# A change to a kernel

A Trainium2 kernel in raw Bass. Each change is traced through the code before it is run; then its result is given, and at the end why.

## The inputs

From the reference program:

~~~python
kernel_name = 'mk_flamingo_gated_d1_seqx_r4_4439c9'
~~~

The reference program's inputs, by name, type and shape:

~~~text
x: float32 [4, 512, 512]
ctx_2048: float32 [4, 512, 512]
g_xattn: float32 [1]
g_ffn: float32 [1]
L0_ffn_Wa: float32 [512, 1536]
L0_ffn_Wp: float32 [512, 512]
L0_ffn_w_std: float32 [16]
L0_ffn_w_rec: float32 [16]
~~~

## The kernel

This version passes the check below. Parts that the changes do not touch are left out, as marked.

~~~python
import concourse.bass as bass
from concourse import mybir
from concourse.alu_op_type import AluOpType as ALU
from contextlib import ExitStack
FP32 = mybir.dt.float32
FP32R = mybir.dt.float32r
BF16 = mybir.dt.bfloat16
U16 = mybir.dt.uint16
U32 = mybir.dt.uint32
ACT = mybir.ActivationFunctionType
AX = mybir.AxisListType
B, T, C = 4, 512, 512
H, D, R = 16, 32, 8
DS = D - R
P = 128
PV_ROWS = 64 + D + 1
NT = T // P
NK = C // P
# ... lines 19 to 22 left out
FP8_MAX, ACT_EPS, W_EPS, LN_EPS = 448.0, 1e-4, 1e-6, 1e-5
MAGIC, MIN_NORMAL, EXPONENT_BITS = 1.5 * 2.0 ** 20, 2.0 ** -6, 0x7F80
MAX_UNITS = [[(3, 0)], [(2, 0), (0, 384)], [(1, 0)]]
EXP_UNITS = [[(0, 0)], [(1, 0), (3, 384)], [(2, 0)]]
PROB_COL = [0, 512, 1024, 896]
# ... lines 28 to 41 stand in the diff
    ["Q3", "", "", ""],
    ["K3", "", "", "Y0"],
    ["Y1", "", "", ""],
    ["Y2", "", "", "Y3"],
    ["Y4", "", "", ""],
# ... lines 47 to 58 stand in the diff
    def __call__(self, ins, wait=lambda eng, sem, count: eng.wait_ge(sem, count)):
        self.n += 1
        ins.then_inc(self.sem, 1)
        wait(self.eng, self.sem, self.base + self.n)
    def at(self, base):
        self.base, self.n = base, 0
def flamingo_block(nc, x, ctx, g_xattn, g_ffn, wa, wp, w_std, w_rec, out):
    es = ExitStack()
    with es:
        def sb(name, shape, dt=FP32):
            return es.enter_context(nc.sbuf_tensor(name, shape, dt))
        def pb(name, dt=FP32):
            return es.enter_context(nc.psum_tensor(name, [P, 512], dt))
        def sem(name):
            return es.enter_context(nc.semaphore(name))
# ... lines 74 to 81 left out
        x_all = sb("x_all", [P, 2, NT, C])
        ctx_raw = sb("ctx_raw", [P, NT, C])
        tile_buf = sb("tile_buf", [P, 4, C])
# ... lines 85 to 88 left out
        values = sb("values", [P, T])
        def magic(n, k):
# ... lines 91 to 97 stand in the diff
        gates = sb("gates", [P, 2])
        wsr = sb("wsr", [P, 2, H])
        root_col = sb("root_col", [2 * H, 1])
        wsr_root = sb("wsr_root", [P, 2, H])
        neg_half = sb("neg_half", [P, NT])
# ... lines 103 to 107 left out
        tails = [x_all[:, 1, 1 + 2 * (i // 2), 256 * (i % 2):256 * (i % 2) + 2 * H * R]
                 .rearrange("p (q h e) -> p q h e", q=2, h=H) for i in range(NK)]
        late_raw = qk_hi[:].bitcast(FP32).rearrange("p g w t -> p (g w t)")[:, 0:NF]
# ... lines 111 to 123 stand in the diff
        max_bank = [pb("max_bank0"), pb("max_bank1")]
        exp_bank = [pb("exp_bank0"), pb("exp_bank1")]
        pv_bank = pb("pv_bank")
        turn_bank = pb("turn_bank")
# ... lines 128 to 138 left out
        s_wscaled = sem("s_wscaled")
        s_whi = sem("s_whi")
# ... lines 141 to 150 stand in the diff
        s_xscale = sem("s_xscale")
        s_scaled = sem("s_scaled")
# ... lines 153 to 158 stand in the diff
        s_cross, s_x1 = sem("s_cross"), sem("s_x1")
        s_qk, s_qkhi, s_qklo = sem("s_qk"), sem("s_qkhi"), sem("s_qklo")
# ... lines 161 to 177 left out
        def wait_apart(eng, sem, count):
            if not isinstance(count, int):
# ... lines 180 to 190 stand in the diff
        def first_bank(p):
            return (turn_bank, exp_bank[0])[p % 2]
        block = es.enter_context(nc.Block())
        @block.sync
        def _(sp):
# ... lines 196 to 198 left out
            def load_tiles(n, parity):
                for i in range(NT):
                    sp.dma_start(x_all[:, parity, i, :], x_v[n, i, :, :]).then_inc(s_xload[i], 16)
            def load_ctx(n):
                for i in range(NT):
# ... lines 204 to 208 left out
                    sp.dma_start(dst, src).then_inc(s_ctxload[i], 16)
            def stack(n, u, first=False):
# ... lines 211 to 213 left out
                for dst, w, parts in ((q_stack, 0, (qk_hi, qk_lo, qk_hi)), (k_stack, 1, (qk_hi, qk_hi, qk_lo))):
                    wait_apart(sp, s_qklo, 8 * n + 2 * g + w + 1)
                    for j in range(2):
                        rows = slice(D * (2 * (u % 2) + j), D * (2 * (u % 2) + j) + D)
                        for a, part in enumerate(parts):
                            sp.dma_start(dst[D * a:D * a + D, s, j, :].bitcast(FP32),
                                         part[rows, g % 2, w, :].bitcast(FP32)).then_inc(s_stack[s], 16)
# ... lines 221 to 223 left out
            for k in range(NK):
                sp.dma_start(raw_w[k], wa_v[:, k, :]).then_inc(s_wload[k], 16)
            sp.wait_ge(s_scaled, NT)
            load_ctx(1)
            sp.wait_ge(s_wvlo, NK)
            sp.dma_start(raw_wp, wp.rearrange("(k p) c -> p k c", p=P)).then_inc(s_wload[NK], 16)
            for u in range(SLOTS):
                stack(0, u, first=True)
            def body(b, more, ctx_more):
                if more:
                    for i in range(NT):
                        if isinstance(b, int):
                            dst, src = x_all[:, (b + 1) % 2, i, :], x_v[b + 1, i, :, :]
                        else:
                            dst = x_all[:, bass.ds((b + 1) % 2, 1), i, :]
                            src = x_v[bass.ds(b + 1, 1), i, :, :].rearrange("a p c -> p a c")
                        sp.dma_start(dst, src).then_inc(s_xload[i], 16)
# ... lines 241 to 247 stand in the diff
                        stack(b + 1, u)
                for done in () if late_output(b) else (B - 2, b) if isinstance(b, int) else (b,):
                    for i in range(NT):
                        wait_apart(sp, s_outt, FIRST_OUT + NT * done + i + 1)
                        if isinstance(done, int):
                            dst, src = out_v[done, i, :, :], x_all[:, done % 2, i, :]
                        else:
                            dst = out_v[bass.ds(done, 1), i, :, :].rearrange("a p c -> p a c")
                            src = x_all[:, bass.ds(done % 2, 1), i, :]
                        sp.dma_start(dst, src).then_inc(s_store, 16)
                if not late_output(b):
                    wait_apart(sp, s_store, 16 * NT * b + 16 * NT)
# ... lines 260 to 264 left out
        def _(pool):
            chain = Chain(pool, s_pool)
            pool.memset(neg_half[:], -0.5).then_inc(s_begun, 1)
# ... lines 268 to 276 left out
            pool.memset(k_stack[96:97, :, :, :].bitcast(FP32), 1.0).then_inc(s_const, 1)
            pool.wait_ge(s_const, 3)
# ... lines 279 to 295 stand in the diff
                return scales.unsqueeze(2).broadcast_to([P, NK, P])
            def scale_up(n, k):
                buf = tile_buf[:, k % 4, :]
# ... lines 299 to 304 stand in the diff
                    src, up = buf, x_up[:, k - NT, :]
                pool.tensor_tensor(blocks(buf), blocks(src), spread(up), ALU.mult).then_inc(s_scaled, 1)
            def quantise(n, k):
                buf = tile_buf[:, k % 4, :]
                pool.wait_ge(s_magic, 8 * n + k + 1)
                chain(pool.tensor_tensor(buf, buf, magic(n, k), ALU.add))
                pool.tensor_tensor(buf, buf, magic(n, k), ALU.subtract).then_inc(s_round, 1)
            def zero_future(b, u, j):
# ... lines 313 to 317 left out
                last = pool.affine_select(out=fourth, in_=fourth, compare_op=ALU.is_ge, fill=0.0,
                                          base=0, pattern=[[1, P]], channel_multiplier=-1)
                if j:
                    last.then_inc(s_causal, 1)
            def weight_lo(k):
# ... lines 323 to 325 left out
                hi = w_hi[:, k, :].bitcast(FP32)
# ... lines 327 to 330 left out
                pool.tensor_tensor(qk[:, :, DS:D], tail.rearrange("p q h e -> p (q h) e"),
                                   qk_h[:, :, DS:D], ALU.subtract).then_inc(s_wlo, 1)
            def weight_lo_v(k):
# ... lines 334 to 343 stand in the diff
                chain(pool.tensor_tensor(buf, buf, magic(0, NT + i), ALU.add))
                pool.tensor_tensor(buf, buf, magic(0, NT + i), ALU.subtract).then_inc(s_round, 1)
            inv_std1(0)
# ... lines 347 to 363 stand in the diff
            weight_lo(1)
            inv_std2(0, 0)
            weight_lo(2)
            inv_std2(0, 1)
# ... lines 368 to 400 stand in the diff
            def split_product(dst, l_hi, l_lo, r_hi, r_lo, done):
                for k in range(NK):
                    pe.matmul(dst, l_hi(k), r_hi(k), start=(k == 0), stop=False)
                    pe.matmul(dst, l_hi(k), r_lo(k), start=False, stop=False)
                    last = pe.matmul(dst, l_lo(k), r_hi(k), start=False, stop=(k == NK - 1))
                last.then_inc(done, 1)
            def turn(src, done, bank=turn_bank):
# ... lines 408 to 413 stand in the diff
                return lambda k: t[:, k, lo:lo + n]
            def side(kind, i, n, more, first=False):
                if kind in "WX":
                    k = i + (NT if kind == "X" else 0)
                    pe.wait_ge(s_quant, 8 * n + k + 1)
                    if k:
                        pe.wait_ge(s_tlo, 12 * n + k)
                    turn(tile_buf[:, k % 4, :], s_turn)
                elif kind == "H":
# ... lines 423 to 428 stand in the diff
                    elif not first:
                        pe.wait_ge(s_qklo, 8 * n - 1 + i)
                    pe.wait_ge(s_tlo, NT + 1 + i if first else 12 * n + NT + i + 1)
                    split_product(mm_bank[i % 2][:], rows_of(xt_hi, i), rows_of(xt_lo, i),
                                  cols_of(wt_hi, 0, C), cols_of(wt_lo, 0, C), s_cross)
                elif kind == "V":
                    if i < 2:
                        pe.wait_ge(s_qklo, 1 + i if first else 8 * n + 3 + i)
# ... lines 437 to 440 left out
                else:
                    w, g = (0 if kind in "qQ" else 1), i
                    if g == 0:
                        pe.wait_ge(s_x1, NT * n + 3 + w)
# ... lines 445 to 453 left out
                    at = C * w + P * g
                    split_product(mm_bank[w][:], cols_of(w_hi, at, P), cols_of(w_lo, at, P),
                                  cols_of(xt_hi, 0, T), cols_of(xt_lo, 0, T), s_qk)
            def scores_for_max(n, u, j, k, first=False):
# ... lines 458 to 463 left out
                for i, col in MAX_UNITS[k]:
                    width = P * (i + 1)
                    last = pe.matmul(bank[:, col:col + width], q_stack[0:96, s, j, P * i:P * i + P],
# ... lines 467 to 471 left out
            def scores_t(b, u, j, k):
# ... lines 473 to 478 left out
                for i, col in EXP_UNITS[k]:
                    last = pe.matmul(bank[:, col:col + T - P * i], k_stack[0:97, s, j, P * i:P * i + P],
                                     q_stack[0:97, s, j, P * i:T], start=True, stop=True)
                last.then_inc(s_st, 1)
            def weighted_values(b, u):
# ... lines 484 to 488 left out
                for m in range(NT):
                    for j in range(2):
                        last = pe.matmul(pv_bank[64 * j:64 * j + D + 1, P * m:T], v_aug[:, m, 2 * u + j, :],
# ... lines 492 to 494 left out
            def turn_values(b, u):
                pe.wait_ge(s_pvcopy, 8 * b + u + 1)
                for i in range(NT):
                    last = pe.transpose(pv_bank[:, P * i:P * i + PV_ROWS], values[0:PV_ROWS, P * i:P * i + P],
# ... lines 499 to 506 left out
            def out_half(b, half):
# ... lines 508 to 511 left out
                for k in (2, 3) if second else (0, 1):
# ... lines 513 to 515 left out
                    last = pe.matmul(bank, y_l, wp_hi[:, k, :], start=False, stop=(k == NK - 1))
                if second:
                    last.then_inc(s_wpmm, 1)
# ... lines 519 to 525 left out
            def late_half(half):
                b, i = B - 2, half // 2
                if half % 2 == 0 and i < 2:
                    pe.wait_ge(s_qklo, 8 * (B - 1) + 7 + i)
                elif half % 2 == 0:
                    pe.wait_ge(s_outt, FIRST_OUT + NT * b + i - 1)
# ... lines 532 to 537 stand in the diff
                if kind in "WX":
                    pe.wait_ge(s_quant, p + 1)
                else:
                    pe.wait_ge(s_hn, i + 1)
                if p >= 2:
                    pe.wait_ge(s_tlo, p - 1)
                turn(first_x[:, i, :] if kind == "X" else tile_buf[:, i, :], s_turn, first_bank(p))
                for k in {5: (0,), 6: (1,), 7: (2, 3)}.get(p, ()):
                    side("S", k, 0, True, first=True)
# ... lines 547 to 553 stand in the diff
            pe.wait_ge(s_const, 3)
# ... lines 555 to 560 left out
            side("V", 3, 0, True, first=True)
            for unit in (4, 5):
# ... lines 563 to 572 stand in the diff
                            side(kind, i, b if kind in "VQK" else b + 1, more)
                def max_pair(n, u, pair):
# ... lines 575 to 604 left out
                if more:
                    side("V", 0, n, more)
                weighted_values(b, STEPS - 1)
# ... lines 608 to 613 stand in the diff
                    max_pair(n, 0, 0)
                    side("V", 2, n, more)
                    max_pair(n, 0, 1)
# ... lines 617 to 626 stand in the diff
            act.dma_start(gates[:, 1:2], g_ffn.partition_broadcast(P)).then_inc(s_small, 16)
# ... lines 628 to 633 left out
            def turned_hi(k, n):
                act.wait_ge(s_turn, 12 * n + k + 1)
                dst = (wt_hi if k < NT else xt_hi)[:, :, P * (k % 4):P * (k % 4) + P]
                act.activation(dst, turn_bank[:].rearrange("p (k c) -> p k c", k=NK), ACT.Copy).then_inc(s_thi, 1)
            def scale_down(n, k):
                act.wait_ge(s_round, 8 * n + k + 1)
                for j in range(NK):
                    down = w_down[:, NK * k + j:NK * k + j + 1] if k < NT else x_down[:, k - NT, j:j + 1]
# ... lines 642 to 647 stand in the diff
                        act.wait_ge(s_stack[s], 192 * (2 * n + g // 2))
                act.wait_ge(s_qk, 8 * n + 2 * g + w + 1)
                act.activation(qk_hi[:, g % 2, w, :], mm_bank[w][:], ACT.Copy).then_inc(s_qkhi, 1)
            def side(kind, i, n):
                if kind in "WXH":
                    turned_hi("WXH".index(kind) * NT + i, n)
                elif kind == "V":
                    act.wait_ge(s_v, NT * n + i + 1)
                    act.activation(v_aug[:, i, :, 0:D], mm_bank[i % 2][:].rearrange("p (h d) -> p h d", h=H),
                                   ACT.Copy).then_inc(s_vcopy, 1)
                elif kind in "qkQK":
                    qk_split_hi(0 if kind in "qQ" else 1, i, n)
            def negate_max(n, u):
                s = u % SLOTS
                act.wait_ge(s_mt, 8 * n + u + 1)
                act.activation(neg_max[:], turned_max, ACT.Copy, scale=-1.0).then_inc(s_neg, 1)
# ... lines 664 to 673 left out
            def first_hi(p):
                kind, i = FIRST_TURNS[p]
                act.wait_ge(s_turn, p + 1)
                act.activation((wt_hi if kind == "W" else xt_hi)[:, :, P * i:P * i + P],
                               first_bank(p)[:].rearrange("p (k c) -> p k c", k=NK), ACT.Copy).then_inc(s_thi, 1)
            def first_down(p):
# ... lines 680 to 682 left out
                else:
                    act.wait_ge(s_round, i + 1 if kind == "W" else NT + i)
                for j in range(NK):
                    if kind == "W":
                        part, down = tile_buf[:, i, P * j:P * j + P], w_down[:, NK * i + j:NK * i + j + 1]
                    else:
                        part, down = first_x[:, i, P * j:P * j + P], x_down[:, i, j:j + 1]
                    last = act.activation(part, part, ACT.Copy, scale=down)
                last.then_inc(s_quant, 1)
            def weight_hi(k):
                act.wait_ge(s_wscaled, k + 1)
                raw = raw_w[k]
                act.activation(w_hi[:, k, 0:2 * C].rearrange("p (h e) -> p h e", e=D)[:, :, 0:DS],
                               raw[:, 0:2 * H * DS].rearrange("p (h e) -> p h e", e=DS), ACT.Copy)
                act.activation(w_hi[:, k, 0:2 * C].rearrange("p (h e) -> p h e", e=D)[:, :, DS:D],
# ... lines 698 to 704 stand in the diff
                if p >= NT:
# ... lines 706 to 711 stand in the diff
            qk_split_hi(0, 0, 0, first=True)
            qk_split_hi(1, 0, 0, first=True)
            act.wait_ge(s_wload[NK], 16)
            act.activation(wp_hi[:], raw_wp, ACT.Copy).then_inc(s_whi, 1)
            for i in range(3):
                side("V", i, 0)
# ... lines 718 to 727 stand in the diff
                        scale_down(b + 1, k)
                def exp_pair(u, pair):
                    for unit in (2 * pair, 2 * pair + 1):
                        exponentials(b, u, unit // 3, unit % 3)
                def y_hi(i):
                    act.wait_ge(s_yt, NT * b + i + 1)
# ... lines 734 to 741 stand in the diff
                    if u:
                        copy_values(b, u - 1)
                    exp_pair(u, 0)
                    evacuate(u, 1)
                    exp_pair(u, 1)
                    evacuate(u, 2)
                    exp_pair(u, 2)
                    evacuate(u, 3)
                copy_values(b, STEPS - 1)
                if more:
                    side("V", 0, b + 1)
                    side("V", 1, b + 1)
                for i in range(3):
                    y_hi(i)
                if more:
                    side("V", 2, b + 1)
                    side("V", 3, b + 1)
                y_hi(3)
            per_batch(act, body)
# ... lines 761 to 770 stand in the diff
                                         ctx_raw[:, i, :].rearrange("p (k c) -> p k c", k=NK),
                                         AX.X, ALU.max, apply_absolute_value=True)
                if i == NT - 1:
                    last.then_inc(s_amax, 1)
            def scales(amax, up, down, eps):
                chain(dve.tensor_scalar(down, amax, eps, None, ALU.max))
# ... lines 777 to 785 stand in the diff
                if i == NT - 1:
                    chain(last, wait_apart)
# ... lines 788 to 801 stand in the diff
                if first and i == 0:
                    chain(last)
                else:
                    last.then_inc(s_xscale, 1)
            def rounding(n, k):
                dve.wait_ge(s_scaled, 8 * n + k + 1)
                m = magic(n, k)
                chain(dve.tensor_scalar(m.bitcast(U16), tile_buf[:, k % 4, :].bitcast(U16)[:, 1::2],
                                        EXPONENT_BITS, None, ALU.bitwise_and))
                dve.tensor_scalar(m, m, MIN_NORMAL, MAGIC, ALU.max, ALU.mult).then_inc(s_magic, 1)
            def turned_lo(k, n):
                dve.wait_ge(s_thi, 12 * n + k + 1)
                hi, lo = (wt_hi, wt_lo) if k < NT else (xt_hi, xt_lo)
                cols = slice(P * (k % 4), P * (k % 4) + P)
                dve.tensor_tensor(lo[:, :, cols], turn_bank[:].rearrange("p (k c) -> p k c", k=NK),
                                  hi[:, :, cols].bitcast(FP32), ALU.subtract).then_inc(s_tlo, 1)
            def residual(n, i):
                dve.wait_ge(s_cross, NT * n + i + 1)
                chain(dve.scalar_tensor_tensor(x_tile(n, i), like_x(mm_bank[i % 2][:], n), gates[:, 0:1],
# ... lines 821 to 832 stand in the diff
                                  ALU.subtract).then_inc(s_qklo, 1)
# ... lines 834 to 840 left out
            def maxima(n, u, j, k):
                unit = 3 * j + k
                wait_apart(dve, s_sm, 48 * n + 6 * u + unit + 1)
                for i, col in MAX_UNITS[k]:
                    width = P * (i + 1)
                    last = dve.tensor_tensor_reduce(max_bank[unit % 2][:, col:col + width], max_bank[unit % 2][:, col:col + width],
                                                    causal[:, T - width:T], 1.0, -3.0e38, ALU.add, ALU.max,
                                                    row_max[:, u % 2, NT * j + i:NT * j + i + 1])
                last.then_inc(s_max, 1)
            def normalise(b, u):
# ... lines 851 to 854 left out
                dve.tensor_tensor(y[:, :, 2 * D * u:2 * D * u + 2 * D].rearrange("p i (j d) -> p j i d", j=2),
                                  pv[:, :, :, 0:D], rd.unsqueeze(3).broadcast_to([P, 2, NT, D]),
# ... lines 857 to 863 stand in the diff
                chain(dve.tensor_scalar(m.bitcast(U16), first_x[:, i, :].bitcast(U16)[:, 1::2],
                                        EXPONENT_BITS, None, ALU.bitwise_and))
                return dve.tensor_scalar(m, m, MIN_NORMAL, MAGIC, ALU.max, ALU.mult)
            def first_rounding(i):
                buf = first_x[:, i, :]
                blocks = buf.rearrange("p (k c) -> p k c", k=NK)
# ... lines 870 to 872 left out
                dve.tensor_tensor(buf, buf, magic(0, NT + i), ALU.subtract).then_inc(s_xround, 1)
            def first_lo(p):
                kind, i = FIRST_TURNS[p]
                dve.wait_ge(s_thi, p + 1)
                hi, lo = (wt_hi, wt_lo) if kind == "W" else (xt_hi, xt_lo)
                cols = slice(P * i, P * i + P)
                dve.tensor_tensor(lo[:, :, cols], first_bank(p)[:].rearrange("p (k c) -> p k c", k=NK),
                                  hi[:, :, cols].bitcast(FP32), ALU.subtract).then_inc(s_tlo, 1)
            def weight_chunk(k):
# ... lines 882 to 886 left out
                for q in range(2):
                    dve.tensor_tensor(std[:, q], std[:, q],
                                      wsr_root[:, 0, :].unsqueeze(2).broadcast_to([P, H, DS]), ALU.mult)
                    last = dve.tensor_tensor(low[:, q], low[:, q],
# ... lines 891 to 896 left out
            for i in range(NT):
# ... lines 898 to 922 stand in the diff
                                    ALU.is_gt))
            dve.wait_ge(s_spread, 1)
            chain(dve.tensor_copy(wsr_root[:].rearrange("p q h -> p (q h)"), exp_bank[1][:, 0:2 * H]))
            first_magic(3).then_inc(s_magic, 1)
# ... lines 927 to 934 left out
            residual(0, 1)
# ... lines 936 to 986 stand in the diff
                def output(b, i):
                    dve.wait_ge(s_wpmm, NT * b + i + 1)
# ... lines 989 to 996 stand in the diff
                for u in range(STEPS):
# ... lines 998 to 1014 left out
                def y_lo(i):
# ... lines 1016 to 1033 stand in the diff
    import concourse.bacc as bacc
    from concourse.bass_utils import run_bass_kernel_spmd
# ... lines 1036 to 1045 left out
~~~

## The check

Each version is built for the chip and then run in the instruction-level simulator with its race detector on. The run must end, and the outputs must be finite and agree with the reference within bounds. A version can fail by a data race, a semaphore race, a deadlock, NaN or inf, wrong values, a read of memory that it has not written, or a refusal by the build. The simulator fills memory that was never written with NaN and refuses most reads of bytes that still belong to an earlier tile.

## Change 1, to the kernel above

~~~diff
--- before.py
+++ after.py
@@ -28,14 +28,14 @@
 UNIT_COL = [0, 512, 1024]
 UNIT_LEN = [512, 512, 256]
 FILL = [
-    ["Q2", "", "", "K2"],
-    ["Q3", "W0", "", "W1"],
-    ["K3", "W2", "", "W3"],
-    ["X0", "X1", "S0", ""],
-    ["S1 X2", "X3", "", "S2"],
-    ["S3", "H0", "", "H1"],
-    ["H2", "H3", "", "q0"],
-    ["k0", "", "q1", "k1"],
+    ["Q2", "W0", "", "W1"],
+    ["K2", "W2", "", "W3"],
+    ["Q3", "", "", ""],
+    ["K3", "X0", "", "X1"],
+    ["S0", "X2", "S1", "X3"],
+    ["S2", "H0", "H1", "S3"],
+    ["", "H2", "H3", "A0"],
+    ["q0", "A1", "k0", "q1 k1"],
 ]
 LAST_FILL = [
     ["Q2", "", "", "K2"],
@@ -47,12 +47,15 @@
     ["Y5", "", "", "Y6"],
     ["", "", "", "Y7"],
 ]
-DOWN = {(1, 0): [0], (1, 2): [1], (2, 0): [2], (2, 2): [3],
-        (2, 3): [4], (3, 0): [5], (3, 2): [6], (4, 0): [7]}
-DVE_CHAIN, POOL_CHAIN = 43, 11
-def pieces(u, gap, more):
+DOWN = {(0, 0): [0], (0, 2): [1], (1, 0): [2], (1, 2): [3],
+        (3, 0): [4], (3, 2): [5], (4, 0): [6], (4, 2): [7]}
+LN1 = {(1, 0): [0], (1, 1): [1], (1, 3): [2], (2, 0): [3]}
+LN2 = {(5, 0): [0, 1], (6, 0): [2, 3]}
+DVE_CHAIN, POOL_CHAIN = 40, 14
+def pieces(u, gap, more, ctx_more):
     for name in (FILL if more else LAST_FILL)[u][gap].split():
-        yield name[0], int(name[1])
+        if name[0] != "A" or ctx_more:
+            yield name[0], int(name[1])
 class Chain:
     def __init__(self, eng, sem):
         self.eng, self.sem, self.base, self.n = eng, sem, 0, 0
@@ -91,7 +94,7 @@
             if isinstance(n, int) and n == 0:
                 place = (values if k < NT else x_all[:, 1, 2, :])[:, 256 * (k % 2):256 * (k % 2) + 256]
             else:
-                place = y[:, k % 2, 256:512]
+                place = ctx_raw[:, k % NT, 0:256]
             return place.bitcast(BF16)
         ident = sb("ident", [P, P])
         causal = sb("causal", [P, T], BF16)
@@ -111,13 +114,16 @@
         raw_w = [work[:, 0:NF], work[:, NF:2 * NF], work[:, 2 * NF:3 * NF], late_raw]
         raw_wp = y[:]
         first_x = qk_lo[:].bitcast(FP32).rearrange("p g w t -> p (g w) t")
-        w_amax, w_top = sb("w_amax", [P, NT * NK]), sb("w_top", [P, NT * NK])
+        w_amax = sb("w_amax", [P, NT * NK])
+        w_top = tile_buf[0:NT * NK, 3, P:P + 1]
+        w_top_row = tile_buf[0:NT * NK, 3, 0:P]
         w_up, w_down = sb("w_up", [P, NT * NK]), sb("w_down", [P, NT * NK])
         x_amax = sb("x_amax", [P, NT, NK])
         x_up, x_down = sb("x_up", [P, NT, NK]), sb("x_down", [P, NT, NK])
         bn1, mv1 = sb("bn1", [P, NT, 6]), sb("mv1", [P, NT, 2])
         bn2, mv2 = sb("bn2", [P, NT, 6]), sb("mv2", [P, NT, 2])
         rstd1, rstd2 = sb("rstd1", [P, NT]), sb("rstd2", [P, NT])
+        shift1, shift2 = sb("shift1", [P, NT]), sb("shift2", [P, NT])
         row_max = sb("row_max", [P, 2, 8])
         neg_max = sb("neg_max", [8, P], FP32R)
         rden = sb("rden", [P, 8])
@@ -141,10 +147,13 @@
         s_wlo = sem("s_wlo")
         s_wvlo = sem("s_wvlo")
         s_xround = sem("s_xround")
+        s_xup = sem("s_xup")
         s_xload = [sem(f"s_xload{i}") for i in range(NT)]
         s_ctxload = [sem(f"s_ctxload{i}") for i in range(NT)]
         s_amax = sem("s_amax")
+        s_amaxt = sem("s_amaxt")
         s_top = sem("s_top")
+        s_topt = sem("s_topt")
         s_wscale = sem("s_wscale")
         s_var1, s_rstd1 = sem("s_var1"), sem("s_rstd1")
         s_rstd2 = sem("s_rstd2")
@@ -153,6 +162,7 @@
         s_magic = sem("s_magic")
         s_round = sem("s_round")
         s_quant = sem("s_quant")
+        s_xn = sem("s_xn")
         s_hn = sem("s_hn")
         s_turn = sem("s_turn")
         s_thi, s_tlo = sem("s_thi"), sem("s_tlo")
@@ -180,11 +190,15 @@
                 count = eng.to_reg(count)
                 eng.wait_ge(s_begun, 1)
             eng.wait_ge(sem, count)
-        def per_batch(eng, body, peeled=1):
-            with eng.Fori(0, B - peeled) as b:
-                body(b, True)
-            for b in range(B - peeled, B):
-                body(b, b < B - 1)
+        def per_batch(eng, body):
+            with eng.Fori(0, B - 2) as b:
+                body(b, True, True)
+            body(B - 2, True, False)
+            body(B - 1, False, False)
+        def x_tile(n, i):
+            return x_all[:, n % 2, i, :] if isinstance(n, int) else x_all[:, bass.ds(n % 2, 1), i, :]
+        def like_x(ap, n):
+            return ap if isinstance(n, int) else ap.unsqueeze(1)
         def late_output(b):
             return isinstance(b, int) and b == B - 2
         FIRST_TURNS = [(name[0], int(name[1])) for name in "W0 X0 W1 W2 W3 X1 X2 X3 H0 H1 H2 H3".split()]
@@ -241,7 +255,7 @@
                 for u in range(SLOTS, STEPS):
                     stack(b, u)
                 if ctx_more:
-                    wait_apart(sp, s_scaled, 8 * b + 8 + NT)
+                    wait_apart(sp, s_round, 8 * b + 16)
                     load_ctx(b + 2)
                 if more:
                     for u in range(SLOTS):
@@ -279,17 +293,16 @@
             pool.memset(v_aug[:, :, :, D:D + 1], 1.0)
             pool.memset(half, 0.5)
             chain(pool.memset(ones, 1.0))
-            def top(n):
-                wait_apart(pool, s_amax, n + 1)
-                pool.partition_all_reduce(w_top[:], w_amax[:], P, bass.bass_isa.ReduceOp.max).then_inc(s_top, 1)
-            def inv_std(n, mv, rstd, lo, hi, var_sem, rstd_sem, count):
+            def inv_std(n, mv, rstd, shift, lo, hi, var_sem, rstd_sem, count):
                 wait_apart(pool, var_sem, count)
+                pool.tensor_scalar(shift[:, lo:hi], mv[:, lo:hi, 0], -1.0, None, ALU.mult)
                 chain(pool.tensor_scalar(rstd[:, lo:hi], mv[:, lo:hi, 1], LN_EPS, None, ALU.add))
-                pool.tensor_tensor(rstd[:, lo:hi], rstd[:, lo:hi], neg_half[:, lo:hi], ALU.pow).then_inc(rstd_sem, 1)
+                chain(pool.tensor_tensor(rstd[:, lo:hi], rstd[:, lo:hi], neg_half[:, lo:hi], ALU.pow))
+                pool.tensor_tensor(shift[:, lo:hi], shift[:, lo:hi], rstd[:, lo:hi], ALU.mult).then_inc(rstd_sem, 1)
             def inv_std1(n):
-                inv_std(n, mv1, rstd1, 0, NT, s_var1, s_rstd1, n + 1)
+                inv_std(n, mv1, rstd1, shift1, 0, NT, s_var1, s_rstd1, n + 1)
             def inv_std2(n, pair):
-                inv_std(n, mv2, rstd2, 2 * pair, 2 * pair + 2, s_x1, s_rstd2, NT * n + 2 * pair + 2)
+                inv_std(n, mv2, rstd2, shift2, 2 * pair, 2 * pair + 2, s_x1, s_rstd2, NT * n + 2 * pair + 2)
             def blocks(ap):
                 return ap.rearrange("p (k c) -> p k c", k=NK)
             def spread(scales):
@@ -299,6 +312,8 @@
                 if k < NT:
                     if k == 0:
                         pool.wait_ge(s_wscale, n + 1)
+                    if not (isinstance(n, int) and n == 0):
+                        pool.wait_ge(s_turn, 12 * n - 3 + k)
                     src, up = ctx_raw[:, k, :], w_up[:, NK * k:NK * k + NK]
                 else:
                     pool.wait_ge(s_xscale, NT * n + k - NT + 1)
@@ -334,10 +349,6 @@
                 v0 = 2 * H * DS
                 pool.tensor_tensor(w_lo[:, k, 2 * C:NF], raw_w[k][:, v0:v0 + C],
                                    w_hi[:, k, 2 * C:NF].bitcast(FP32), ALU.subtract).then_inc(s_wvlo, 1)
-            def first_scale_up(i):
-                pool.wait_ge(s_xscale, i)
-                buf = blocks(first_x[:, i, :])
-                pool.tensor_tensor(buf, buf, spread(x_up[:, i, :]), ALU.mult).then_inc(s_scaled, 1)
             def first_round(i):
                 buf = first_x[:, i, :]
                 pool.wait_ge(s_magic, NT + i)
@@ -347,17 +358,13 @@
             pool.wait_ge(s_small, 96)
             chain(pool.tensor_scalar(root_col[:], root_col[:], 1e-8, None, ALU.max))
             pool.tensor_tensor(root_col[:], root_col[:], half, ALU.pow).then_inc(s_root, 1)
-            top(0)
             scale_up(0, 0)
             scale_up(0, 1)
             for k in range(NT):
                 quantise(0, k)
                 if k + 2 < NT:
                     scale_up(0, k + 2)
-            first_scale_up(1)
-            first_scale_up(2)
             first_round(1)
-            first_scale_up(3)
             first_round(2)
             first_round(3)
             weight_lo(0)
@@ -368,33 +375,43 @@
             weight_lo(3)
             for k in (3, 0, 1, 2):
                 weight_lo_v(k)
+            pool.sem_inc(s_round, 1)
+            scale_up(1, 0)
+            scale_up(1, 1)
+            quantise(1, 0)
+            scale_up(1, 2)
+            quantise(1, 1)
+            scale_up(1, 3)
+            quantise(1, 2)
+            quantise(1, 3)
             pool.wait_ge(s_whi, NK + 1)
             pool.tensor_tensor(wp_lo[:], raw_wp, wp_hi[:].bitcast(FP32), ALU.subtract).then_inc(s_wvlo, 1)
-            pool.sem_inc(s_scaled, 1)
-            pool.sem_inc(s_round, 1)
             first = chain.n
-            def body(b, more):
+            def body(b, more, ctx_more):
                 n = b + 1
-                chain.at(first + POOL_CHAIN * b)
-                before = {0: [(top, []), (scale_up, [0]), (scale_up, [1])],
-                          1: [(inv_std1, []), (scale_up, [3]), (quantise, [2])],
-                          2: [(quantise, [4]), (scale_up, [5])],
-                          3: [(scale_up, [7]), (quantise, [6])],
-                          4: [(inv_std2, [0])],
-                          5: [(inv_std2, [1])]}
-                after = {0: [(quantise, [0]), (scale_up, [2]), (quantise, [1])],
-                         1: [(quantise, [3]), (scale_up, [4])],
-                         2: [(quantise, [5]), (scale_up, [6])],
-                         3: [(quantise, [7])]}
+                if more:
+                    chain.at(first + POOL_CHAIN * b)
+                mid = {2: [(scale_up, n, 5)],
+                       3: [(quantise, n, 5), (scale_up, n, 7)]}
+                after = {0: [(inv_std1, n)],
+                         1: [(scale_up, n, 4)],
+                         2: [(quantise, n, 4), (scale_up, n, 6)],
+                         3: [(quantise, n, 6), (quantise, n, 7)],
+                         4: [(inv_std2, n, 0)],
+                         5: [(inv_std2, n, 1)]}
+                if ctx_more:
+                    mid[7] = [(scale_up, n + 1, 0), (scale_up, n + 1, 1)]
+                    after[7] = [(quantise, n + 1, 0), (scale_up, n + 1, 2), (quantise, n + 1, 1),
+                                (scale_up, n + 1, 3), (quantise, n + 1, 2), (quantise, n + 1, 3)]
                 for u in range(STEPS):
-                    for f, a in before.get(u, []) if more else []:
-                        f(n, *a)
                     zero_future(b, u, 0)
+                    for f, *a in mid.get(u, []) if more else []:
+                        f(*a)
                     zero_future(b, u, 1)
-                    for f, a in after.get(u, []) if more else []:
-                        f(n, *a)
-                if more:
-                    assert chain.n == POOL_CHAIN, chain.n
+                    for f, *a in after.get(u, []) if more else []:
+                        f(*a)
+                if ctx_more:
+                    assert chain.n == POOL_CHAIN, ("POOL_CHAIN", chain.n)
             per_batch(pool, body)
         @block.tensor
         def _(pe):
@@ -408,6 +425,15 @@
                 for k in range(NK):
                     last = pe.transpose(bank[:, P * k:P * k + P], src[:, P * k:P * k + P], ident[:])
                 last.then_inc(done, 1)
+            def ctx_turn(i, n):
+                if i == 0:
+                    pe.wait_ge(s_amax, n + 1)
+                    if not (isinstance(n, int) and n == 0):
+                        pe.wait_ge(s_tlo, 12 * n)
+                    pe.transpose(turn_bank[0:NT * NK, 0:P], w_amax[:], ident[:]).then_inc(s_amaxt, 1)
+                else:
+                    pe.wait_ge(s_top, n + 1)
+                    pe.transpose(turn_bank[:, 0:NT * NK], w_top_row, ident[0:NT * NK, 0:NT * NK]).then_inc(s_topt, 1)
             def rows_of(t, i):
                 return lambda k: t[:, k, P * i:P * i + P]
             def cols_of(t, lo, n):
@@ -423,6 +449,8 @@
                     pe.wait_ge(s_hn, NT * n + i + 1)
                     pe.wait_ge(s_tlo, 12 * n + 8 + i)
                     turn(tile_buf[:, i % 4, :], s_turn)
+                elif kind == "A":
+                    ctx_turn(i, n + 1)
                 elif kind == "S":
                     if i >= 2:
                         pe.wait_ge(s_x1, NT * n + i - 1)
@@ -532,6 +560,8 @@
                 out_half(b, half)
             pe.wait_ge(s_cleared, 1)
             pe.wait_ge(s_const, 1)
+            ctx_turn(0, 0)
+            ctx_turn(1, 0)
             pe.wait_ge(s_diag, 1)
             pe.matmul(exp_bank[1][:, 0:2 * H], ones, root_diag, start=True, stop=True).then_inc(s_spread, 1)
             for p, (kind, i) in enumerate(FIRST_TURNS):
@@ -547,7 +577,9 @@
             pe.wait_ge(s_tlo, 12)
             pe.wait_ge(s_wlo, NK)
             side("q", 0, 0, True)
+            ctx_turn(0, 1)
             side("k", 0, 0, True)
+            ctx_turn(1, 1)
             pe.wait_ge(s_wvlo, NK)
             for i in range(3):
                 side("V", i, 0, True, first=True)
@@ -563,10 +595,9 @@
                 scores_for_max(0, 0, 1, unit - 3, first=True)
             pe.wait_ge(s_vcopy, NT)
             side("k", 1, 0, True)
-            pe.wait_ge(s_wvlo, NK + 1)
-            def body(b, more):
+            def body(b, more, ctx_more):
                 def fill(u, gap):
-                    for kind, i in pieces(u, gap, more):
+                    for kind, i in pieces(u, gap, more, ctx_more):
                         if kind == "Y":
                             late_half(i)
                         else:
@@ -608,6 +639,8 @@
                 if more:
                     side("V", 1, n, more)
                 turn_values(b, STEPS - 1)
+                if ctx_more:
+                    pe.wait_ge(s_wscale, n + 2)
                 for i in range(3):
                     turn_y(b, i)
                 if more:
@@ -617,10 +650,11 @@
                     side("V", 3, n, more)
                     max_pair(n, 0, 2)
                 turn_y(b, 3)
+                pe.wait_ge(s_wvlo, NK + 1)
                 if not late_output(b):
                     for i in range(NT):
                         out_product(b, i, more)
-            per_batch(pe, body, peeled=2)
+            per_batch(pe, body)
         @block.scalar
         def _(act):
             act.dma_start(gates[:, 0:1], g_xattn.partition_broadcast(P)).then_inc(s_small, 16)
@@ -642,6 +676,27 @@
                     part = tile_buf[:, k % 4, P * j:P * j + P]
                     last = act.activation(part, part, ACT.Copy, scale=down)
                 last.then_inc(s_quant, 1)
+            def layernorm(n, i, rstd, shift, first=False):
+                buf = first_x[:, i, :] if first else tile_buf[:, i, :]
+                return act.activation(like_x(buf, n), x_tile(n, i), ACT.Identity,
+                                      bias=shift[:, i:i + 1], scale=rstd[:, i:i + 1])
+            def layernorm_x(n, i, first=False):
+                if i == 0:
+                    act.wait_ge(s_rstd1, n + 1)
+                if not first:
+                    act.wait_ge(s_turn, 12 * n + i + 1)
+                layernorm(n, i, rstd1, shift1, first).then_inc(s_xn, 1)
+            def layernorm_x1(n, i):
+                if i % 2 == 0:
+                    act.wait_ge(s_rstd2, 2 * n + i // 2 + 1)
+                act.wait_ge(s_turn, 12 * n + NT + i + 1)
+                layernorm(n, i, rstd2, shift2).then_inc(s_hn, 1)
+            def first_scale_up(i):
+                act.wait_ge(s_xscale, i)
+                for j in range(NK):
+                    part = first_x[:, i, P * j:P * j + P]
+                    last = act.activation(part, part, ACT.Copy, scale=x_up[:, i, j:j + 1])
+                last.then_inc(s_xup, 1)
             def qk_split_hi(w, g, n, first=False):
                 if not first and w == 0:
                     for s in (2 * g % SLOTS, 2 * g % SLOTS + 1):
@@ -698,7 +753,11 @@
                                tails[k].rearrange("p q h e -> p (q h) e"), ACT.Copy)
                 act.activation(w_hi[:, k, 2 * C:NF], raw[:, 2 * H * DS:2 * H * DS + C],
                                ACT.Copy).then_inc(s_whi, 1)
+            for i in range(NT):
+                layernorm_x(0, i, first=True)
             for p in range(2 * NT):
+                if 1 <= p <= 3:
+                    first_scale_up(p)
                 first_down(p)
                 if 1 <= p <= NT:
                     first_hi(p - 1)
@@ -706,6 +765,10 @@
                     first_hi(p)
             for k in range(NK):
                 weight_hi(k)
+            layernorm_x1(0, 0)
+            layernorm_x1(0, 1)
+            layernorm_x1(0, 2)
+            layernorm_x1(0, 3)
             for p in range(2 * NT, 3 * NT):
                 first_hi(p)
             act.wait_ge(s_wvlo, 1)
@@ -718,10 +781,10 @@
             qk_split_hi(0, 1, 0, first=True)
             side("V", 3, 0)
             qk_split_hi(1, 1, 0, first=True)
-            def body(b, more):
+            def body(b, more, ctx_more):
                 def fill(u, gap):
-                    for kind, i in pieces(u, gap, more):
-                        if kind != "Y":
+                    for kind, i in pieces(u, gap, more, ctx_more):
+                        if kind not in "YA":
                             side(kind, i, b if kind in "VQK" else b + 1)
                 def down(u, gap):
                     for k in DOWN.get((u, gap), []) if more else []:
@@ -734,8 +797,13 @@
                     act.activation(wt_hi[:, :, P * i:P * i + P], y_bank[i][:].rearrange("p (k c) -> p k c", k=NK),
                                    ACT.Copy).then_inc(s_yhi, 1)
                 def evacuate(u, gap):
+                    fill(u, gap)
+                    if more:
+                        for i in LN1.get((u, gap), []):
+                            layernorm_x(b + 1, i)
+                        for i in LN2.get((u, gap), []):
+                            layernorm_x1(b + 1, i)
                     down(u, gap)
-                    fill(u, gap)
                 for u in range(STEPS):
                     negate_max(b, u)
                     evacuate(u, 0)
@@ -761,10 +829,6 @@
         @block.vector
         def _(dve):
             chain = Chain(dve, s_dve)
-            def x_tile(n, i):
-                return x_all[:, n % 2, i, :] if isinstance(n, int) else x_all[:, bass.ds(n % 2, 1), i, :]
-            def like_x(ap, n):
-                return ap if isinstance(n, int) else ap.unsqueeze(1)
             def ctx_maximum(n, i):
                 dve.wait_ge(s_ctxload[i], 16 * n + 16)
                 last = dve.tensor_reduce(w_amax[:, NK * i:NK * i + NK],
@@ -777,9 +841,13 @@
                 chain(dve.reciprocal(up, down))
                 dve.tensor_scalar(up, up, FP8_MAX, None, ALU.mult)
                 return dve.tensor_scalar(down, down, 1.0 / FP8_MAX, None, ALU.mult)
+            def ctx_top(n):
+                dve.wait_ge(s_amaxt, n + 1)
+                chain(dve.tensor_reduce(w_top, turn_bank[0:NT * NK, 0:P], AX.X, ALU.max))
+                dve.tensor_copy(w_top_row, w_top.broadcast_to([NT * NK, P])).then_inc(s_top, 1)
             def ctx_scales(n):
-                dve.wait_ge(s_top, n + 1)
-                scales(w_top[:], w_up[:], w_down[:], W_EPS).then_inc(s_wscale, 1)
+                dve.wait_ge(s_topt, n + 1)
+                scales(turn_bank[:, 0:NT * NK], w_up[:], w_down[:], W_EPS).then_inc(s_wscale, 1)
             def x_stat(n, i):
                 wait_apart(dve, s_xload[i], 16 * n + 16)
                 last = dve.bn_stats(bn1[:, i, :], x_tile(n, i))
@@ -788,14 +856,9 @@
                     for t in range(NT):
                         last = dve.bn_aggr(mv1[:, t, :], bn1[:, t, :])
                     last.then_inc(s_var1, 1)
-            def layernorm_x(n, i, first=False):
-                if i == 0:
-                    dve.wait_ge(s_rstd1, n + 1)
-                if not first:
-                    dve.wait_ge(s_turn, 12 * n + i + 1)
+            def x_scales(n, i, first=False):
                 buf = first_x[:, i, :] if first else tile_buf[:, i, :]
-                chain(dve.tensor_scalar(like_x(buf, n), x_tile(n, i), mv1[:, i, 0:1], rstd1[:, i:i + 1],
-                                        ALU.subtract, ALU.mult))
+                dve.wait_ge(s_xn, NT * n + i + 1)
                 chain(dve.tensor_reduce(x_amax[:, i, :], buf.rearrange("p (k c) -> p k c", k=NK),
                                         AX.X, ALU.max, apply_absolute_value=True))
                 last = scales(x_amax[:, i, :], x_up[:, i, :], x_down[:, i, :], ACT_EPS)
@@ -821,12 +884,6 @@
                                                x_tile(n, i), ALU.mult, ALU.add), wait_apart)
                 chain(dve.bn_stats(bn2[:, i, :], x_tile(n, i)), wait_apart)
                 dve.bn_aggr(mv2[:, i, :], bn2[:, i, :]).then_inc(s_x1, 1)
-            def layernorm_x1(n, i):
-                if i % 2 == 0:
-                    dve.wait_ge(s_rstd2, 2 * n + i // 2 + 1)
-                dve.wait_ge(s_turn, 12 * n + NT + i + 1)
-                dve.tensor_scalar(like_x(tile_buf[:, i, :], n), x_tile(n, i), mv2[:, i, 0:1],
-                                  rstd2[:, i:i + 1], ALU.subtract, ALU.mult).then_inc(s_hn, 1)
             def qk_split_lo(w, g, n):
                 dve.wait_ge(s_qkhi, 8 * n + 2 * g + w + 1)
                 dve.tensor_tensor(qk_lo[:, g % 2, w, :], mm_bank[w][:], qk_hi[:, g % 2, w, :].bitcast(FP32),
@@ -857,7 +914,7 @@
                                   ALU.mult).then_inc(s_norm, 1)
             def first_magic(i):
                 if i:
-                    dve.wait_ge(s_scaled, NT + i)
+                    dve.wait_ge(s_xup, i)
                 if i == 3:
                     dve.wait_ge(s_round, NT + 1)
                 m = magic(0, NT + i)
@@ -898,25 +955,26 @@
                 x_stat(0, i)
             for i in range(NT):
                 ctx_maximum(0, i)
+            ctx_top(0)
+            x_scales(0, 0, first=True)
             ctx_scales(0)
-            layernorm_x(0, 0, first=True)
-            rounding(0, 0)
-            rounding(0, 1)
             dve.wait_ge(s_root, 1)
             dve.wait_ge(s_const, 1)
             dve.tensor_scalar(root_diag, ident[0:2 * H, 0:2 * H], root_col[:, 0:1], None,
                               ALU.mult).then_inc(s_diag, 1)
+            x_scales(0, 1, first=True)
+            rounding(0, 0)
+            rounding(0, 1)
             first_rounding(0)
-            layernorm_x(0, 1, first=True)
             rounding(0, 2)
             rounding(0, 3)
             first_lo(0)
             first_lo(1)
-            layernorm_x(0, 2, first=True)
+            x_scales(0, 2, first=True)
             first_lo(2)
             first_magic(1).then_inc(s_magic, 1)
             first_lo(3)
-            layernorm_x(0, 3, first=True)
+            x_scales(0, 3, first=True)
             first_magic(2).then_inc(s_magic, 1)
             first_lo(4)
             chain(dve.tensor_scalar(swap, wsr[:, 1, :].unsqueeze(2).broadcast_to([P, H, R]), 0.1, None,
@@ -936,51 +994,57 @@
             weight_chunk(3)
             residual(0, 2)
             residual(0, 3)
-            layernorm_x1(0, 0)
-            layernorm_x1(0, 1)
-            layernorm_x1(0, 2)
-            layernorm_x1(0, 3)
+            for i in range(NT):
+                ctx_maximum(1, i)
             first_lo(8)
             first_lo(9)
             first_lo(10)
             first_lo(11)
+            dve.sem_inc(s_magic, 1)
+            dve.sem_inc(s_xscale, 1)
             qk_split_lo(0, 0, 0)
+            ctx_top(1)
             qk_split_lo(1, 0, 0)
+            ctx_scales(1)
+            rounding(1, 0)
+            rounding(1, 1)
             dve.wait_ge(s_const, 2)
             maxima(0, 0, 0, 0)
+            rounding(1, 2)
             maxima(0, 0, 0, 1)
             qk_split_lo(0, 1, 0)
+            rounding(1, 3)
             maxima(0, 0, 0, 2)
             maxima(0, 0, 1, 0)
             maxima(0, 0, 1, 1)
             maxima(0, 0, 1, 2)
             qk_split_lo(1, 1, 0)
-            dve.sem_inc(s_magic, 1)
-            dve.sem_inc(s_xscale, 1)
             first = chain.n
             dve.sem_inc(s_outt, FIRST_OUT)
-            own = {(0, -1): [(ctx_maximum, [0]), (ctx_maximum, [1]), (ctx_maximum, [2]), (ctx_maximum, [3])],
-                   (0, 0): [(ctx_scales, [])],
-                   (0, 1): [(x_stat, [0]), (x_stat, [1])],
-                   (0, 2): [(rounding, [0]), (x_stat, [2])],
-                   (0, 3): [(x_stat, [3]), (rounding, [1])],
-                   (1, 0): [(rounding, [2])],
-                   (1, 1): [(rounding, [3])],
-                   (1, 2): [(layernorm_x, [0])],
-                   (2, -1): [(layernorm_x, [1])],
-                   (2, 0): [(rounding, [4])],
-                   (2, 2): [(rounding, [5]), (layernorm_x, [2])],
-                   (2, 3): [(layernorm_x, [3])],
-                   (3, 0): [(rounding, [6])],
-                   (3, 1): [(rounding, [7])],
-                   (5, -1): [(layernorm_x1, [0]), (layernorm_x1, [1])],
-                   (5, 1): [(layernorm_x1, [2]), (layernorm_x1, [3])]}
-            def body(b, more):
+            own = {(0, 2): [(x_stat, 0), (x_stat, 1)],
+                   (0, 3): [(x_stat, 2), (x_stat, 3)],
+                   (1, 1): [(x_scales, 0)],
+                   (1, 3): [(x_scales, 1)],
+                   (2, 0): [(x_scales, 2)],
+                   (2, 1): [(x_scales, 3)],
+                   (2, 2): [(rounding, 4)],
+                   (2, 3): [(rounding, 5)],
+                   (3, 1): [(rounding, 6)],
+                   (3, 3): [(rounding, 7)]}
+            own_ctx = {(5, 0): [(ctx_maximum, 0)],
+                       (5, 1): [(ctx_maximum, 1)],
+                       (5, 3): [(ctx_maximum, 2)],
+                       (6, 0): [(ctx_maximum, 3)],
+                       (7, 3): [(rounding, 0)]}
+            def body(b, more, ctx_more):
                 n = b + 1
-                chain.at(first + DVE_CHAIN * b)
+                if more:
+                    chain.at(first + DVE_CHAIN * b)
                 def fill(u, gap):
-                    for kind, i in pieces(u, gap, more):
-                        if kind != "Y":
+                    for kind, i in pieces(u, gap, more, ctx_more):
+                        if kind == "A":
+                            (ctx_scales if i else ctx_top)(n + 1)
+                        elif kind != "Y":
                             side(kind, i, b if kind in "VQK" else n)
                         elif i % 2:
                             output(B - 2, i // 2)
@@ -989,8 +1053,10 @@
                     dve.scalar_tensor_tensor(x_tile(b, i), like_x(mm_bank[i % 2][:], b), gates[:, 1:2],
                                              x_tile(b, i), ALU.mult, ALU.add).then_inc(s_outt, 1)
                 def beside(u, gap):
-                    for f, a in own.get((u, gap), []) if more else []:
-                        f(n, *a)
+                    for f, k in own.get((u, gap), []) if more else []:
+                        f(n, k)
+                    for f, k in own_ctx.get((u, gap), []) if ctx_more else []:
+                        f(n + 1, k)
                 def max_pair(n, u, pair):
                     for unit in (2 * pair, 2 * pair + 1):
                         maxima(n, u, unit // 3, unit % 3)
@@ -1016,18 +1082,22 @@
                     dve.wait_ge(s_yhi, NT * b + i + 1)
                     dve.tensor_tensor(wt_lo[:, :, P * i:P * i + P], y_bank[i][:].rearrange("p (k c) -> p k c", k=NK),
                                       wt_hi[:, :, P * i:P * i + P].bitcast(FP32), ALU.subtract).then_inc(s_ylo, 1)
+                if ctx_more:
+                    rounding(n + 1, 1)
                 for i in range(3):
                     y_lo(i)
                 if more:
                     for pair in range(3):
                         max_pair(n, 0, pair)
+                        if ctx_more and pair < 2:
+                            rounding(n + 1, 2 + pair)
                 y_lo(3)
                 if not late_output(b):
                     for i in range(NT):
                         output(b, i)
-                if more:
-                    assert chain.n == DVE_CHAIN, chain.n
-            per_batch(dve, body, peeled=2)
+                if ctx_more:
+                    assert chain.n == DVE_CHAIN, ("DVE_CHAIN", chain.n)
+            per_batch(dve, body)
 _INS = ["x", "ctx_2048", "g_xattn", "g_ffn", "L0_ffn_Wa", "L0_ffn_Wp", "L0_ffn_w_std", "L0_ffn_w_rec"]
 def kernel(**inputs):
     import numpy as np
~~~

### Trace

1. The hunks, in order:
 - `FILL`, `DOWN`, `LN1`, `LN2`, the chain constants and `pieces` get a new schedule and an "A" piece.
 - `magic(n, k)` for n ≥ 1 moves from `y` to `ctx_raw[:, k % NT, 0:256]`.
 - `w_top` and `w_top_row` become slices of `tile_buf[.., 3, ..]`; `shift1` and `shift2` are new.
 - `s_xup`, `s_amaxt`, `s_topt` and `s_xn` are new semaphores.
 - `per_batch` loops B-2 times, then peels two bodies; `x_tile` and `like_x` move outward.
 - sync: `load_ctx(b + 2)` waits on `s_round`.
 - gpsimd: `top` and `first_scale_up` go, `inv_std` also makes `shift`, context tiles 0..3 of batch 1 are quantised in the prologue, and `pool.sem_inc(s_scaled, 1)` goes.
 - tensor: `ctx_turn` transposes through `turn_bank`.
 - scalar: both layernorms and `first_scale_up` arrive, the latter raising `s_xup`.
 - vector: `ctx_top` and `x_scales` are new; the prologue and `own` are reordered.

2. Chain constants. On gpsimd each batch has 8 `quantise` chains and three `inv_std` calls. The old total is 8 + 3 = 11. The new one is 8 + 3·2 = 14, equal to `POOL_CHAIN`. On vector the old printed chains are layernorm_x 4·4, rounding 8, ctx_scales 2, x_stat 1 and residual 8, which make 35, so left-out code supplies 8. The new ones are x_scales 3·4 = 12, rounding 8, ctx_top 1, ctx_scales 2, x_stat 1 and residual 8, which make 32. Adding 8 gives 40, equal to `DVE_CHAIN`. The asserts hold.

3. `w_top` in `tile_buf`. For n = 0, `ctx_top(0)` writes 16 partitions of slot 3, columns 0..128. `ctx_turn(1, 0)` reads them after `s_top`. `scale_up(0, 3)` overwrites the slot only after `s_wscale`, which follows `s_topt`. For n = 1, the last reader of slot 3 is the H3 transpose. `first_lo(11)` precedes `ctx_top(1)` on vector and waits for `s_thi` 12, which lies behind that transpose. The row and the scalar column (128) do not overlap. This closes.

4. `ctx_turn` operands. `turn_bank[0:16, 0:128]` comes from a [128, 16] input and a 128-wide identity. `turn_bank[:, 0:16]` comes from a [16, 128] input and a 16-wide identity. All are SBUF in, PSUM out. `ctx_turn(0, 1)` waits for `s_tlo` ≥ 12, so the H3 readers of the bank are done. The ACT layernorm, `ACT.Identity` with pointer bias and scale, computes x·rstd - mean·rstd, which the Trainium skill's ScalarE page allows as func(scale·in + bias). These close.

5. The prologue on scalar, first trips. `FIRST_TURNS` is W0 X0 W1 W2 W3 X1 ... The loop is `if 1 <= p <= 3: first_scale_up(p)`, then `first_down(p)`, then `if 1 <= p <= NT` leading to `first_hi(p - 1)`. The order is therefore:
 - p = 0: first_down(0).
 - p = 1: first_scale_up(1), first_down(1), first_hi(0).
 - p = 2: first_scale_up(2), first_down(2), first_hi(1).
 `first_scale_up(2)` begins `act.wait_ge(s_xscale, i)`, so it needs `s_xscale` ≥ 2.

6. Who raises `s_xscale`? `x_scales(0, 0, first=True)` takes the branch `if first and i == 0: chain(last)` and gives no increment. `x_scales(0, 1, first=True)` gives 1, and `x_scales(0, 2, first=True)` gives 2. The extra `dve.sem_inc(s_xscale, 1)` comes much later on the same queue. The vector order is `rounding(0, 2)`, `rounding(0, 3)`, `first_lo(0)`, `first_lo(1)`, then `x_scales(0, 2, first=True)`.

7. Can `first_lo(1)` finish first? It begins `dve.wait_ge(s_thi, p + 1)`, so it needs `s_thi` ≥ 2. `first_hi(0)` gives 1 in trip p = 1. The second increment is `first_hi(1)`, which the scalar queue holds behind `first_scale_up(2)` in trip p = 2. That instruction waits for `x_scales(0, 2)`, which the vector queue holds behind `first_lo(1)`. The cycle is closed: scalar waits for `s_xscale` 2 and vector waits for `s_thi` 2. In the old code gpsimd did the second scaling, so scalar had no such wait ahead of `first_hi(1)`.

8. Could a left-out line raise either semaphore? In the passing code `s_xscale` for batch 0 was three increments plus one `sem_inc`, exactly the 4 that `NT * n + k - NT + 1` needs at n = 1. `s_thi` likewise counts 12 for batch 0, from twelve `first_hi` calls. There is no room for a hidden increment.

9. Trips before the cycle. `first_scale_up(1)` needs `x_scales(0, 1)`, which precedes the roundings on vector and waits only for `s_xn` ≥ 2 from the scalar layernorms issued before the loop. W0's quantisation and X0's rounding follow without needing `s_thi`. Execution therefore reaches step 7.

10. A second count, `s_scaled`. The old batch 0 gave 4 from `scale_up`, 3 from gpsimd's `first_scale_up` and 1 from `sem_inc`, which is 8. Now it gives 4, since the ACT version raises `s_xup` and the `sem_inc` is gone. `rounding(1, 0)` still has `dve.wait_ge(s_scaled, 8 * n + k + 1)`, which is 9. gpsimd issues `scale_up(1, 0)` and `scale_up(1, 1)`, reaching 6, then `quantise(1, 0)` waits for `s_magic` ≥ 9. Batch 0 leaves `s_magic` at 8 (4 roundings, 3 first_magic, 1 `sem_inc`), and `rounding(1, 0)` is to supply the ninth. This is a second independent cycle, met later.

11. `ctx_raw` as the place of `magic`. Tile k is read by `scale_up(n, k)` before `rounding` writes there, and the reload waits for `s_round` 8b + 16, the last quantise of batch b + 1. The count at batch 0 is 4 + 3 + 1 = 8, so the offset is right. This closes.

12. Ranking. The `s_xscale`/`s_thi` cycle between scalar and vector is met in the prologue on every schedule, because both queues are in order. The `s_scaled` shortfall would stop the kernel afterwards even without it. No race or refusal was found ahead of them. The forecast is that the run stops with engines waiting on each other.

Verdict before the run: it deadlocks (chance of passing: 2 in 100).

### Result

The version deadlocked.

~~~text
DeadlockException: Deadlock detected!
simulate(): machine quiescent with 41 timeline(s) still parked — deadlock:
  core 0 I-1198: parked on SemWait { wait: SyncWait { sync_type: semaphore, id: 139, ant_name: Some("s_quant"), wait_mode: sem_ge_imm, wait_value: Some(3), wait_reg: None }, receive_overhead_ns: 12 }
  core 0 I-3659: parked on SemWait { wait: SyncWait { sync_type: semaphore, id: 135, ant_name: Some("s_xscale"), wait_mode: sem_ge_imm, wait_value: Some(2), wait_reg: None }, receive_overhead_ns: 8 }
  core 0 I-4779: parked on SemWait { wait: SyncWait { sync_type: semaphore, id: 143, ant_name: Some("s_thi"), wait_mode: sem_ge_imm, wait_value: Some(2), wait_reg: None }, receive_overhead_ns: 7 }
[cut]
~~~

## Trying a fix

Step 7's cycle shows: `s_xscale` at 2 (I-3659), `s_thi` at 2 (I-4779); `s_quant` at 3 follows; the list is cut. `first_scale_up(3)` similarly precedes `first_hi(3)`. Scalings must follow the `first_hi` calls that vector needs; step 10's `s_scaled` count needs four more.

~~~diff
--- before.py
+++ after.py
@@ -377,4 +377,5 @@
                 weight_lo_v(k)
             pool.sem_inc(s_round, 1)
+            pool.sem_inc(s_scaled, NT)
             scale_up(1, 0)
             scale_up(1, 1)
@@ -757,6 +758,6 @@
                 layernorm_x(0, i, first=True)
             for p in range(2 * NT):
-                if 1 <= p <= 3:
-                    first_scale_up(p)
+                if p in (1, 3, 5):
+                    first_scale_up((p + 1) // 2)
                 first_down(p)
                 if 1 <= p <= NT:
~~~

The second scaling now follows `first_hi(1)` and the third follows `first_hi(3)`, each still ahead of the `first_down` that needs its rounding. `s_scaled` reaches 8 before `scale_up(1, 0)`, and every batch-0 wait on it has been met by then. The risk is a race or value fault in the new schedule that the stop hid, above all around `y`, `tile_buf` and `ctx_raw`. The printed counts close, so a pass is more likely than not. Chance of passing: 66 in 100.

The patched version passed the check.

The run confirms that both edits together let the version end, race-free and with right values; it does not test either edit alone, and the patched version was not run on a chip. It cures the fault: the scalings stay on scalar. Given up is the early issue of the second and third scalings. "Scalings must follow" is too strong: moving `x_scales(0, 2)` and `x_scales(0, 3)` above `first_lo(0)` on vector would also break the cycle.

## Why change 1 failed

The deciding rule is the code's own queue order with the Trainium skill's PSUM page, where ScalarE and VectorE queues are strict FIFO: a wait holds back every increment queued behind it. Before the change gpsimd did this scaling, so scalar reached `first_hi(1)` regardless. For the second fault, work that moves to another semaphore leaves its old count short unless the increments are supplied; gpsimd's scalings and one `sem_inc` had supplied these. A chip would hang too.

The trace in hindsight. The forecast was right, and steps 5 to 7 decided it. One detail in step 4 is false: in the prologue H3 is not turned in `turn_bank`, since `first_bank(11)` is `exp_bank[0]`. The last prologue turn there is H2's, and `s_tlo` ≥ 12 covers its reader too, so the step's conclusion stands. The chain sums 14 and 40, and the `s_scaled` and `s_magic` counts, recount as stated. Step 8 infers from the passing code's counts that left-out lines hold no extra increment; the result confirms it for these two waits. Step 2's 8 chains are likewise inferred. Step 10's second cycle was not reached in the failing run; the patched version supplies the four missing increments and ran to the end, but no run had the first cycle cured and the count still short. The trace never tested plain `wait_ge` with register counts in `ctx_turn` and the layernorms; the patched version leaves those lines as they were and passed the check with them.

To carry over. When work moves from one engine to another, list the in-order queues around each new wait, through every engine they wait on, and check that its producer does not stand, directly or through another engine, behind a wait on something the new wait now delays. Recount every semaphore the moved work used to raise.
